# A change to a kernel

A Trainium2 kernel in Tile. Each change is traced through the code before it is run; then its result is given, and at the end why.

## The inputs

From the reference program:

~~~python
kernel_name = 'mk_seq_postln_d1_jaxref_r4_00c25b'
~~~

The reference program's inputs, by name, type and shape:

~~~text
L0_attn_hidden_states: float32 [8, 1024, 256]
L0_attn_Wq: float32 [256, 256]
L0_attn_bq: float32 [256]
L0_attn_Wk: float32 [256, 256]
L0_attn_bk: float32 [256]
L0_attn_Wv: float32 [256, 256]
L0_attn_bv: float32 [256]
L0_attn_Wo: float32 [256, 256]
L0_attn_bo: float32 [256]
L0_attn_gru_const: float32 [1, 16, 1, 1]
L0_attn_gru_W: float32 [8, 16]
L0_attn_gru_b: float32 [8]
L0_attn_rel_embed: float32 [80, 16]
L0_ffn_Wr: float32 [8, 256]
L0_ffn_W1: float32 [8, 256, 1024]
L0_ffn_b1: float32 [8, 1024]
L0_ffn_W2: float32 [8, 1024, 256]
L0_ffn_b2: float32 [8, 256]
L0_ffn_fw1: float32 [256, 1024]
L0_ffn_fb1: float32 [1024]
L0_ffn_fw2: float32 [1024, 256]
L0_ffn_fb2: float32 [256]
~~~

## The kernel

This version passes the check below. Parts that the changes do not touch are left out, as marked.

~~~python
import math
from contextlib import ExitStack
import numpy as np
import concourse.bass as bass
import concourse.tile as tile
from concourse import mybir
from concourse.masks import make_identity
from concourse._compat import with_exitstack
F32 = mybir.dt.float32
BF16 = mybir.dt.bfloat16
I32 = mybir.dt.int32
F32R = mybir.dt.float32r
AF = mybir.ActivationFunctionType
ALU = mybir.AluOpType
AX = mybir.AxisListType
PSUM = bass.MemoryType.PSUM
DRAM = bass.MemoryType.DRAM
P = 128
H, D = 16, 16
NG, HG = 4, 4
E = H * D
NE, TOP_K = 8, 2
FF = 1024
NBUCKET, MAX_DIST = 80, 200
CH = 512
REACH = 192
NEAR = 2
EDGE = (NEAR + 1) * P - 1
STRIP = 2 * EDGE + 2
WIN = P + 2 * REACH
HALF = P // 2
MWIN = (2 * NEAR + 1) * P - HALF
FAR_ROW, SHIFT_ROW = D, D + 8
PRODUCTS = ((0, 0), (0, 1), (0, 2), (1, 0), (1, 1), (2, 0))
R_FAR, R_SHIFT, R_ALL = 6 * D, 6 * D + 24, 6 * D + 26
HP = 2
LEAD = 21
SHIFT_AT = -LEAD % 16
DIVIDE_AT = 10
EPS = 1e-5
META = 5
M_TOK, M_PL, M_W = E, E + 1, E + 3
FAR_AWAY = 1 << 20
FULL, GRAN = 3, 256
def bucket_of(rel):
    rel = np.asarray(rel, np.int32)
    nb = NBUCKET // 2
    exact = nb // 2
    dist = np.abs(rel)
    large = np.log(np.maximum(dist, 1).astype(np.float32) / np.float32(exact))
    large = large / np.float32(math.log(MAX_DIST / exact)) * np.float32(nb - exact)
    large = np.minimum((np.float32(exact) + large).astype(np.int32), nb - 1)
    return (rel > 0) * nb + np.where(dist < exact, dist, large)
def capacity(tokens):
    return max(int(1.25 * (tokens * TOP_K / NE)), 4)
def fallback_rows(tokens):
    return max(-(-(tokens - capacity(tokens)) // P) * P, P)
@with_exitstack
def tile_attention_moe(
# ... lines 60 to 63 left out
    wk: bass.AP,
    wv: bass.AP,
    wo: bass.AP,
    bq: bass.AP,
# ... lines 68 to 73 left out
    rel: bass.AP,
    wr: bass.AP,
    w1: bass.AP,
    b1: bass.AP,
# ... lines 78 to 83 left out
):
    nc = tc.nc
    B, N, _ = x.shape
    T = B * N
    NI = N // P
    NCH = N // CH
    IPC = CH // P
    NK = E // P
    NF = FF // P
    CAP = capacity(T)
    assert CAP % P == 0 and N % CH == 0
    FB0 = NE * CAP
    ROWS = FB0 + fallback_rows(T)
    NT = T // P
    keep = ctx.enter_context(tc.tile_pool(name="keep", bufs=1))
    dram = ctx.enter_context(tc.tile_pool(name="dram", bufs=1, space=DRAM))
    xd = dram.tile([ROWS, E + META], F32, name="xd")
    yd = dram.tile([FB0 + 1, E], F32, name="yd")
    ident = keep.tile([P, P], F32, name="ident")
    make_identity(nc, ident)
    slot_i = [keep.tile([P, NT], I32, name=f"slot_i{k}") for k in range(TOP_K)]
    counts = keep.tile([P, NE + 1], I32, name="counts")
    neghalf = keep.tile([P, NI], F32, name="neghalf")
    nc.vector.memset(neghalf, -0.5)
    def layernorm(ypool, ys, outs, tag):
        n = len(ys)
        mv = ypool.tile([P, n, 2], F32, tag=f"mv{tag}", name="mv")
        for t, y in enumerate(ys):
            st = ypool.tile([P, 6], F32, tag=f"st{tag}", name="st")
            nc.vector.bn_stats(st, y)
            nc.vector.bn_aggr(mv[:, t, :], st)
        rstd = ypool.tile([P, n], F32, tag=f"rstd{tag}", name="rstd")
        nc.vector.tensor_scalar(rstd, mv[:, :, 1], EPS, None, ALU.add)
        rs = ypool.tile([P, n], F32, tag=f"rs{tag}", name="rs")
        nc.gpsimd.tensor_tensor(rs, rstd, neghalf[:, :n], ALU.pow)
        for t, (y, o) in enumerate(zip(ys, outs)):
            nc.vector.tensor_scalar(
                o, y, mv[:, t, 0:1], rs[:, t : t + 1], ALU.subtract, ALU.mult
            )
    with ExitStack() as at:
        cst = at.enter_context(tc.tile_pool(name="cst", bufs=1))
        perb = at.enter_context(tc.tile_pool(name="perb", bufs=2))
        once = at.enter_context(tc.tile_pool(name="once", bufs=1))
        work = at.enter_context(tc.tile_pool(name="work", bufs=2))
        rt = at.enter_context(tc.tile_pool(name="rt", bufs=1))
        ps_s = at.enter_context(tc.tile_pool(name="ps_s", bufs=2, space=PSUM))
        ps_m = at.enter_context(tc.tile_pool(name="ps_m", bufs=1, space=PSUM))
        ps_x = at.enter_context(tc.tile_pool(name="ps_x", bufs=1, space=PSUM))
        ps_o = at.enter_context(tc.tile_pool(name="ps_o", bufs=1, space=PSUM))
        UB = H // HP
        STEPS = NI * NCH
        UNITS = B * UB
        banks = [(ps_x, "bank")]
        def bank(name):
            pool, tag = banks[0]
            banks.append(banks.pop(0))
            return pool.tile([P, CH], F32, tag=tag, name=name)
        def load_x(b):
            xt = perb.tile([P, NI, E + META], F32, tag="xt", name=f"xt{b}")
            nc.sync.dma_start(
                out=xt[:, :, :E], in_=x[b].rearrange("(t p) e -> p t e", p=P)
            )
            batches[b].xt = xt
        def load_piece(b, n, tag="xp", bufs=3):
            xp = work.tile([P, 2, E], F32, tag=tag, name=f"xp{b}_{n}", bufs=bufs)
            nc.sync.dma_start(
                out=xp,
                in_=x[b, n * 2 * P : (n + 1) * 2 * P, :].rearrange(
                    "(t p) e -> p t e", p=P
                ),
            )
            return xp
        first_pieces = [load_piece(0, n) for n in range(3)]
        first_pieces.append(load_piece(0, 3, "rest", 2))
        emb = work.tile([NBUCKET, H], F32, tag="osb", name="emb", bufs=1)
        nc.sync.dma_start(out=emb, in_=rel)
        gb_ld = cst.tile([P, 2, 4], F32, name="gb_ld")
        nc.sync.dma_start(
            out=gb_ld.rearrange("p g o -> p (g o)"), in_=gru_b.to_broadcast([P, 8])
        )
        gw_ld = cst.tile([P, 2, 4], F32, name="gw_ld")
        nc.sync.dma_start(out=gw_ld.rearrange("p g o -> p (g o)"), in_=gru_w)
        gc_sb = cst.tile([P, H], F32, name="gc_sb")
        nc.sync.dma_start(out=gc_sb, in_=gru_c.to_broadcast([P, H]))
        wq_sb = cst.tile([P, NK, E], F32, name="wq_sb")
        wk_sb = cst.tile([P, NK, E], F32, name="wk_sb")
        bq_sb = cst.tile([P, NK], F32, name="bq_sb")
        bk_sb = cst.tile([P, NK], F32, name="bk_sb")
        for sb, src in ((wk_sb, wk), (wq_sb, wq)):
            for k in range(NK):
                nc.scalar.dma_start(
                    out=sb[:, k, :].rearrange("p (h d) -> p h d", d=D),
                    in_=src[k * P : (k + 1) * P, :].rearrange("p (h w) -> p h w", w=32)[
                        :, :, :D
                    ],
                )
        heads_b = dram.tile([2, H, D], F32, name="heads_b")
        nc.scalar.dma_start(
            out=heads_b[0], in_=kcl[8, :].rearrange("(h w) -> h w", w=32)[:, :D]
        )
        for g in range(H // HG):
            nc.scalar.dma_start(
                out=heads_b[1, g * HG : (g + 1) * HG, :],
                in_=bq[:, g].rearrange("(r w) -> r w", w=32)[:HG, :D],
            )
        for sb, which in ((bk_sb, 0), (bq_sb, 1)):
            nc.scalar.dma_start(
                out=sb,
                in_=heads_b[which].rearrange("h d -> (h d)").rearrange("(k p) -> p k", p=P),
            )
        wv_sb = cst.tile([P, NK, E], F32, name="wv_sb")
        wr_sb = cst.tile([P, NK, NE], F32, name="wr_sb")
        wo_sb = cst.tile([P, NK, E], F32, name="wo_sb")
        bo_sb = cst.tile([P, E], F32, name="bo_sb")
        bv_sb = cst.tile([P, E], F32, name="bv_sb")
        def later_weights():
            for sb, src in ((wv_sb, wv), (wr_sb, wr)):
                nc.sync.dma_start(out=sb, in_=src.rearrange("(k p) m -> p k m", p=P))
            nc.sync.dma_start(out=bv_sb, in_=bv.to_broadcast([P, E]))
            nc.sync.dma_start(out=bo_sb, in_=wo[D : D + 1, :].to_broadcast([P, E]))
            for h in range(H):
                k, r = divmod(h * D, P)
                nc.sync.dma_start(
                    out=wo_sb[r : r + D, k, :], in_=wo[h * 32 : h * 32 + D, :]
                )
        scale = 1.0 / math.sqrt(D)
        nc.vector.tensor_scalar(wq_sb, wq_sb, scale, None, ALU.mult)
        nc.vector.tensor_scalar(bq_sb, bq_sb, scale, None, ALU.mult)
        gs = cst.tile([P, 2], F32, name="gs")
        nc.vector.tensor_reduce(gs, gw_ld, AX.X, ALU.add)
        gb = cst.tile([P, 2], F32, name="gb")
        nc.vector.tensor_reduce(gb, gb_ld, AX.X, ALU.add)
        wg = cst.tile([P, NK, H, 2], F32, name="wg")
        nc.vector.tensor_copy(
            wg.rearrange("p k h g -> p (k h) g"),
            gs.unsqueeze(1).to_broadcast([P, NK * H, 2]),
        )
# ... lines 221 to 225 left out
        anti = cst.tile([P, P], F32, name="anti")
# ... lines 227 to 231 left out
        ones = cst.tile([P, P], F32, name="ones")
        nc.gpsimd.memset(ones, 1.0)
        later = cst.tile([P, P], F32, name="later")
# ... lines 235 to 239 left out
        sums = cst.tile([P, 4 * CH // 32], F32, name="sums")
        nc.vector.memset(sums[:32], 1.0)
        ones16 = cst.tile([P, P], BF16, name="ones16")
        nc.gpsimd.tensor_copy(ones16, ones)
        later16 = cst.tile([P, P], BF16, name="later16")
        nc.gpsimd.tensor_copy(later16, later)
        sel = cst.tile([12, 4, 32], BF16, name="sel")
# ... lines 247 to 252 left out
        rank = cst.tile([P, NE], F32, name="rank")
# ... lines 254 to 257 left out
        number = cst.tile([P, NI], F32, name="number")
# ... lines 259 to 262 left out
        stripd = dram.tile([H, STRIP], F32, name="stripd")
        stripb = dram.tile([2, H, STRIP], BF16, name="stripb")
        pe = bank("pe")
        nc.tensor.transpose(pe[:H, :NBUCKET], emb, ident[:NBUCKET, :NBUCKET])
        embT = cst.tile([H, NBUCKET], F32, name="embT")
        nc.vector.tensor_copy(embT, pe[:H, :NBUCKET])
        strip = work.tile([H, STRIP], F32, tag="bias", name="strip")
# ... lines 270 to 277 left out
        back = work.tile([H, STRIP], F32, tag="bias", name="back")
# ... lines 279 to 285 left out
        blocks = dram.tile([H, P, WIN], F32, name="blocks")
# ... lines 287 to 293 left out
        strip16 = work.tile([H, 2, STRIP], BF16, tag="biasb", name="strip16")
        nc.vector.memset(strip16, 0.0)
        nc.vector.tensor_copy(strip16[:, 0, : STRIP - HALF], strip[:, HALF:])
        nc.vector.tensor_tensor(
            strip16[:, 1, : STRIP - HALF], strip[:, : STRIP - HALF], strip[:, HALF:],
            ALU.subtract,
        )
        nc.sync.dma_start(out=stripb.rearrange("a h u -> h a u"), in_=strip16)
        far = bucket_of(np.arange(REACH + 1, N))
        farn = bucket_of(-np.arange(REACH + 1, N))
        assert len(set(far)) == 1 and len(set(farn)) == 1
        farb = cst.tile([P, 2, H], F32, name="farb")
        for side, bk in enumerate((int(farn[0]), int(far[0]))):
            nc.sync.dma_start(
                out=farb[:, side, :], in_=rel[bk : bk + 1, :].to_broadcast([P, H])
            )
        zero = cst.tile([P, 1, E + META], F32, name="zero")
        nc.gpsimd.memset(zero, 0.0)
        gd = [dram.tile([H, N], F32, name=f"gd{i}") for i in range(2)]
        qd = [dram.tile([3, E, N], BF16, name=f"qd{i}") for i in range(2)]
        kd = [dram.tile([3, E, N], BF16, name=f"kd{i}") for i in range(2)]
        dd = [dram.tile([3, E, N // 2], BF16, name=f"dd{i}") for i in range(2)]
        fd = [dram.tile([3, NI, H, N], BF16, name=f"fd{i}") for i in range(2)]
        eps_c = cst.tile([P, NI], F32, name="eps_c")
        nc.vector.memset(eps_c, EPS)
        zero16 = zero[:, 0, :E].bitcast(BF16)
        for t in fd:
            flat = t.rearrange("a j h n -> (a j h n)").rearrange(
# ... lines 322 to 326 left out
        QS = [cst.tile([R_ALL, HP, N], BF16, name=f"qs{i}") for i in range(3)]
        KS = [cst.tile([R_ALL, HP, N], BF16, name=f"ks{i}") for i in range(3)]
        KD = [cst.tile([R_SHIFT, HP, N // 2], BF16, name=f"ks_d{i}") for i in range(2)]
        pattern = once.tile([R_ALL, HP, N], F32, tag="oD", name="pattern")
# ... lines 331 to 334 left out
            for r in range(R_SHIFT, R_ALL):
                nc.sync.dma_start(out=pattern[r : r + 1, h, :], in_=kcr[8:9, :])
        assert B * NI <= 256
        incl = [cst.tile([P, NE + 1, NI], BF16, name=f"incl{i}") for i in range(2)]
        prefix = [cst.tile([P, 2 * NI], BF16, name=f"prefix{i}") for i in range(3)]
        for t in prefix:
            nc.vector.memset(t, 0.0)
        o_acc = ps_o.tile([P, CH], F32, name="o_acc")
        nc.vector.memset(o_acc, 0.0)
        later_weights()
        at.enter_context(tc.manual_schedule())
        def clearing():
            for rows in (xd[:, :], yd[1:, :]):
                per, width = rows.shape[0] // P, rows.shape[1]
                spread = rows.rearrange("(p n) e -> p n e", p=P)
                for lo in range(0, per, 4):
                    n = min(4, per - lo)
                    nc.sync.dma_start(
                        out=spread[:, lo : lo + n, :],
                        in_=zero[:, :, :width].to_broadcast([P, n, width]),
                    )
                    for _ in range(4):
                        yield
            nc.sync.dma_start(out=yd[0:1, :], in_=zero[0:1, 0, :E])
        def first_part(n, parts, rest):
            after(n, lambda: nc.scalar.copy(parts[:, 0, :], rest))
            after(n + 1, lambda: nc.gpsimd.tensor_tensor(
                rest, rest, parts[:, 0, :], ALU.subtract
            ))
        def second_part(n, parts, rest):
            after(n, lambda: nc.scalar.copy(parts[:, 1, :], rest))
            after(n + 1, lambda: nc.gpsimd.tensor_tensor(
                parts[:, 2, :], rest, parts[:, 1, :], ALU.subtract
            ))
        class Batch:
            pass
        def first_parts(parts, rest):
            nc.scalar.copy(parts[:, 0, :], rest)
            nc.gpsimd.tensor_tensor(rest, rest, parts[:, 0, :], ALU.subtract)
        def last_parts(parts, rest):
            nc.scalar.copy(parts[:, 1, :], rest)
            nc.gpsimd.tensor_tensor(parts[:, 2, :], rest, parts[:, 1, :], ALU.subtract)
        BANK, HELD, SLOW, FREE, ODD = range(5)
        waiting = []
        def after(n, what):
            waiting.append([n, what])
        def tick():
            for w in waiting:
                w[0] -= 1
            for w in [w for w in waiting if w[0] <= 0]:
                waiting.remove(w)
                w[1]()
        def prologue(b, pieces):
            me = batches[b]
            xT = once.tile([P, NK, N], F32, tag="xT", name=f"xT{b}")
            for n in range(NI // 2):
                yield BANK
                pt = bank("pt")
                ptv = pt.rearrange("p (k t n) -> p k t n", k=NK, t=2)
                for k in range(NK):
                    for t in range(2):
                        nc.tensor.transpose(
                            ptv[:, k, t, :], pieces[n][:, t, k * P : (k + 1) * P], ident
                        )
                yield HELD
                nc.scalar.copy(
                    xT[:, :, n * 2 * P : (n + 1) * 2 * P],
                    pt.rearrange("p (k n) -> p k n", k=NK),
                )
                if len(pieces) < NI // 2:
                    pieces.append(load_piece(b, len(pieces)))
            streams.start(gating(b, xT))
            yield from halves(b, xT, 0)
            v = perb.tile([P, NI, H, D + 1], F32, tag="v", name=f"v{b}")
            me.v = v
            nc.gpsimd.memset(v[:, :, :, D : D + 1], 1.0)
            for j in range(0, NI, 2):
                yield BANK
                pv = bank("pv")
                pvv = pv.rearrange("p (j e) -> p j e", j=2)
                for jj in range(2):
                    for k in range(NK):
                        nc.tensor.matmul(
                            pvv[:, jj, :],
                            xT[:, k, (j + jj) * P : (j + jj + 1) * P],
                            wv_sb[:, k, :],
                            start=(k == 0),
                            stop=(k == NK - 1),
                        )
                yield SLOW
                for jj in range(2):
                    nc.vector.tensor_tensor(
                        v[:, j + jj, :, 0:D],
                        pvv[:, jj, :].rearrange("p (h d) -> p h d", h=H),
                        bv_sb.rearrange("p (h d) -> p h d", h=H),
                        ALU.add,
                    )
            yield from halves(b, xT, 1)
        def gating(b, xT):
            me = batches[b]
            z = work.tile([P, NI, H, 2], F32, tag="z", name="z", bufs=1)
            for t in range(0, NI, 4):
                yield BANK
                pg = bank("pg")[:, : 8 * H].rearrange("p (t m) -> p t m", t=4)
                for tt in range(4):
                    for k in range(NK):
# ... lines 441 to 455 left out
            z = z.rearrange("p t h g -> p (t h) g")
            nc.scalar.activation(z, z, AF.Tanh, scale=0.5)
            yield FREE
            nc.gpsimd.tensor_scalar(z, z, 0.5, 0.5, ALU.mult, ALU.add)
            g3 = rt.tile([P, NI, 3, H], F32, tag="g", name="g")
# ... lines 461 to 474 left out
            yield BANK
            pr = bank("pr")
            nc.tensor.matmul(
                pr[:, : NI * H].rearrange("p (t h) -> p t h", t=NI), anti, g,
# ... lines 479 to 481 left out
            me.grev = rt.tile([P, NI, H], F32, tag="grev", name="grev", bufs=2)
            nc.scalar.copy(me.grev.rearrange("p t h -> p (t h)"), pr[:, : NI * H])
            for c in range(NCH):
                yield BANK
                pt = bank("pgt")[: 3 * H, :]
                for i in range(IPC):
                    nc.tensor.transpose(
# ... lines 489 to 493 left out
                gT = rt.tile([H, CH], F32, tag="gT", name="gT", bufs=2)
                nc.scalar.copy(gT, pt[:H, :])
                parts = work.tile([3 * H, 3, CH], BF16, tag="parts", name="parts", bufs=3)
                nc.scalar.copy(parts[:, 0, :], pt)
                yield SLOW
                rest = work.tile([3 * H, CH], F32, tag="rest", name="rest")
                nc.vector.tensor_tensor(rest, pt, parts[:, 0, :], ALU.subtract)
                def store(c=c, gT=gT, parts=parts):
                    nc.sync.dma_start(
# ... lines 503 to 520 left out
                second_part(1, parts, rest)
                after(3, store)
            def done():
                me.gated = True
            after(4, done)
        def halves(b, xT, m):
            me = batches[b]
            ms = slice(m * P, (m + 1) * P)
            for c in range(NCH):
                for w_sb, b_sb, dst in ((wk_sb, bk_sb, kd), (wq_sb, bq_sb, qd)):
                    yield BANK
                    cs = slice(c * CH, (c + 1) * CH)
                    bias = b_sb[:, m : m + 1]
                    pq = bank("pq")
                    for k in range(NK):
                        nc.tensor.matmul(
# ... lines 537 to 540 left out
                    parts = work.tile([P, 3, CH], BF16, tag="parts", name="parts", bufs=3)
                    nc.scalar.activation(
                        parts[:, 0, :], pq, AF.Identity, bias=bias, scale=1.0
                    )
                    pv = pq.rearrange("p (j a n) -> p j a n", a=2, n=HALF)
                    if dst is kd:
                        second = rt.tile([P, CH // 2], F32, tag="second", name="second")
                        sv = second.rearrange("p (j n) -> p j n", n=HALF)
                        nc.scalar.activation(
                            sv, pv[:, :, 1, :], AF.Identity, bias=bias, scale=1.0
                        )
                    yield SLOW
                    rest = work.tile([P, CH], F32, tag="rest", name="rest")
                    nc.vector.scalar_tensor_tensor(
                        rest, pq, bias, parts[:, 0, :], ALU.add, ALU.subtract
                    )
                    second_part(1, parts, rest)
                    after(3, lambda t=parts, dst=dst, cs=cs: nc.sync.dma_start(
                        out=dst[b % 2][:, ms, cs].rearrange("a r n -> r a n"), in_=t
                    ))
                    if dst is kd:
                        dif = rt.tile([P, CH // 2], F32, tag="dif", name="dif")
                        dparts = work.tile(
                            [P, 3, CH // 2], BF16, tag="dparts", name="dparts"
                        )
                        nc.vector.scalar_tensor_tensor(
                            dif.rearrange("p (j n) -> p j n", n=HALF),
                            pv[:, :, 0, :], bias, sv, ALU.add, ALU.subtract,
                        )
                        first_part(1, dparts, dif)
                        second_part(3, dparts, dif)
                        after(5, lambda t=dparts, c=c: nc.sync.dma_start(
                            out=dd[b % 2][
                                :, ms, c * (CH // 2) : (c + 1) * (CH // 2)
# ... lines 575 to 577 left out
            def done():
                me.rows = (m + 1) * P
            after(6, done)
        def add_bias(b, t):
            xt = batches[b].xt
            nc.gpsimd.tensor_tensor(
                xt[:, t : t + 2, :E], xt[:, t : t + 2, :E],
                bo_sb.unsqueeze(1).to_broadcast([P, 2, E]), ALU.add,
            )
        def epilogue(b, me):
# ... lines 588 to 605 left out
            mv = rt.tile([P, NI, 2], F32, tag="mva", name="mva")
            for t in range(NI):
                if t % 2 == 0:
                    yield FREE
                st = rt.tile([P, 6], F32, tag="sta", name="sta", bufs=2)
# ... lines 611 to 613 left out
            rs = rt.tile([P, NI], F32, tag="rsa", name="rsa")
            nc.gpsimd.tensor_tensor(rs, mv[:, :, 1], eps_c, ALU.add)
            nc.gpsimd.tensor_tensor(rs, rs, neghalf, ALU.pow)
            off = rt.tile([P, NI], F32, tag="offa", name="offa")
# ... lines 618 to 627 left out
            lg = rt.tile([P, NI, NE], F32, tag="lg", name="lg")
            for t in range(0, NI, 2):
# ... lines 630 to 638 left out
                x1T = rt.tile([P, 2, NK, P], F32, tag="x1T", name="x1T")
# ... lines 640 to 650 left out
            def small(tag, *shape):
                return rt.tile([P, *shape], F32, tag=tag, name=f"{tag}{b}")
            def over_e(a):
                return a.unsqueeze(2).to_broadcast([P, NI, NE])
# ... lines 655 to 707 left out
            def running(e):
                a, c = prefix[1][:, live], prefix[2][:, live]
                add(a, who, prefix[0][:, NI - 1 : 2 * NI - 1])
                add(c, a, prefix[1][:, NI - 2 : 2 * NI - 2])
                if b:
                    add(a, c, before[:, e, NI - 1 : NI].to_broadcast([P, NI]))
                    add(now[:, e, :], a, prefix[2][:, NI - 4 : 2 * NI - 4])
                else:
                    add(now[:, e, :], c, prefix[2][:, NI - 4 : 2 * NI - 4])
            def count(e):
                pc = bank("pc")[:, :NI]
                nc.tensor.matmul(pc, ones16, now[:, e, :], start=True, stop=False)
                nc.tensor.matmul(pc, later16, who, start=False, stop=True)
                return pc
# ... lines 722 to 777 left out
        def scatters(b, xt):
            for t in range(NI):
                col = b * NI + t
                for k in range(TOP_K):
                    yield ODD
                    nc.gpsimd.indirect_dma_start(
# ... lines 784 to 787 left out
                        in_=xt[:, t, :],
                        in_offset=None,
                    )
        batches = [Batch() for _ in range(B)]
        units = [Batch() for _ in range(UNITS)]
        def load_unit(u, which):
            b, hp = divmod(u, UB)
            assert batches[b].gated and batches[b].rows >= (hp + 1) * HP * D
            heads = slice(hp * HP * D, (hp + 1) * HP * D)
            if which == 2:
                nc.sync.dma_start(
                    out=QS[u % 3][R_FAR:R_SHIFT],
# ... lines 800 to 802 left out
                )
            src, dst = ((kd, KS[u % 3]), (dd, KD[u % 2]), (qd, QS[u % 3]))[which]
            for r, parts in enumerate(PRODUCTS):
                nc.sync.dma_start(
                    out=dst[r * D : (r + 1) * D],
                    in_=src[b % 2][parts[which != 2], heads, :].rearrange(
                        "(h d) n -> d h n", d=D
                    ),
                )
        def load_max_bias(u):
            hp = u % UB
            biasb = work.tile([P, HP * 2 * MWIN + HALF], BF16, tag="biasb", name=f"biasb{u}")
            view = biasb[:, : HP * 2 * MWIN].rearrange("p (h a u) -> p h a u", h=HP, a=2)
            sd = stripb[:, :, :]
            for a in range(2):
                nc.sync.dma_start(
                    out=view[:, :, a, :],
                    in_=bass.AP(
                        sd.tensor, sd.offset + (a * H + hp * HP) * STRIP,
                        [[1, P], [STRIP, HP], [1, MWIN]],
                    ),
                )
            units[u].biasb = biasb
        def clear_max_bias(u):
            view = units[u].biasb[:, : HP * 2 * MWIN].rearrange(
                "p (h a u) -> p h a u", h=HP, a=2
            )
            nc.gpsimd.memset(view[:HALF, :, :, :HALF], 0.0)
            nc.gpsimd.memset(view[HALF:, :, :, MWIN - HALF :], 0.0)
        def load_bias(u):
            hp = u % UB
            bias = work.tile([P, HP, WIN], F32, tag="bias", name=f"bias{u}")
            nc.sync.dma_start(
                out=bias,
                in_=blocks[hp * HP : (hp + 1) * HP, :, :].rearrange("h p u -> p h u"),
            )
            units[u].bias = bias
        SPLIT = 4
        def load_gates(u, which):
            b, hp = divmod(u, UB)
            lo, hi = (near(0)[0], near(SPLIT - 1)[1]) if which == 0 else (
                near(SPLIT)[0], near(NI - 1)[1]
            )
            gates = rt.tile([P, HP, hi - lo], F32, tag=f"gates{which}", name=f"gates{u}")
# ... lines 847 to 852 left out
            )
            if which == 0:
                units[u].gates, units[u].gb = {}, {}
            units[u].gates[which] = lo, gates
        def near(j):
            return max(j * P - REACH, 0), min((j + 1) * P + REACH, N)
        def gate_biases(u, j):
            me = units[u]
            lo, hi = near(j)
            off = lo - (j * P - REACH)
            at, gates = me.gates[int(j >= SPLIT)]
            gb_ = work.tile([P, HP, WIN], F32, tag="gb", name=f"gb{u}_{j}", bufs=4)
            nc.gpsimd.tensor_tensor(
                gb_[:, :, off : off + hi - lo],
                me.bias[:, :, off : off + hi - lo],
                gates[:, :, lo - at : hi - at],
                ALU.mult,
            )
            me.gb[j] = gb_
        def diagonal(u, i):
            b, hp = divmod(u, UB)
            dg = work.tile([P, HP, P], BF16, tag="dgb", name=f"dgb{u}_{i}", bufs=8)
            nc.gpsimd.tensor_tensor(
                dg,
                anti.unsqueeze(1).to_broadcast([P, HP, P]),
                batches[b].grev[:, i, hp * HP : (hp + 1) * HP]
                .unsqueeze(2)
                .to_broadcast([P, HP, P]),
                ALU.mult,
            )
            return dg
# ... lines 884 to 907 left out
        def max_first(m):
# ... lines 909 to 916 left out
            if n == 0:
                me.mh = rt.tile([P, HP, NI], F32, tag="mh", name=f"mh{u}", bufs=2)
            me.over = rt.tile([P, CH], F32, tag="over", name="over", bufs=2)
            pm = ps_m.tile([P, CH], F32, tag="pm1", name="pm1")
            half_scores(m, 1, pm)
            nc.scalar.activation(me.over, pm, AF.Relu)
        def max_second(m, common=False):
            pm = bank("pm") if common else ps_m.tile([P, CH], F32, tag="pm0", name="pm0")
            half_scores(m, 0, pm)
            units[m // STEPS].rest = pm
        def max_fold(m):
# ... lines 928 to 930 left out
            nc.vector.tensor_tensor_reduce(
                out=me.over,
                in0=me.rest,
                in1=me.over,
                scale=1.0,
                scalar=-3.0e38,
                op0=ALU.add,
# ... lines 938 to 940 left out
        def shift(u):
            me = units[u]
            pmr = bank("pmr")
            nc.tensor.transpose(
                pmr[: HP * NI, :P], me.mh.rearrange("p h i -> p (h i)"), ident
            )
            yield HELD
            rows = rt.tile([HP * NI, 2, P], BF16, tag="row", name=f"row{u}", bufs=2)
            nc.scalar.mul(rows[:, 0, :], pmr[: HP * NI, :P], -1.0)
            yield SLOW
            nc.vector.scalar_tensor_tensor(
                rows[:, 1, :], pmr[: HP * NI, :P], -1.0, rows[:, 0, :],
                ALU.mult, ALU.subtract,
            )
            def store():
                for a in range(2):
                    nc.sync.dma_start(
                        out=QS[u % 3][R_SHIFT + a : R_SHIFT + a + 1].rearrange(
                            "o h (i q) -> o (h i) q", q=P
                        ),
                        in_=rows[:, a, :],
                    )
            after(1, store)
        def scores(u, j, c):
            me = units[u]
            qs, ks = QS[u % 3], KS[u % 3]
            me.sc = ps_s.tile([P, HP, CH], F32, tag="sc", name=f"sc{u}_{j}")
            for h in range(HP):
                nc.tensor.matmul(
                    me.sc[:, h, :],
                    ks[:, h, j * P : (j + 1) * P],
                    qs[:, h, c * CH : (c + 1) * CH],
                    start=True,
                    stop=True,
                )
        def exps(u, j, c):
# ... lines 977 to 988 left out
            pr = work.tile([P, HP, CH], F32, tag="pr", name=f"pr{u}_{j}", bufs=5)
            nc.scalar.activation(pr, sc, AF.Exp)
            me.pr = (me.pr if c else []) + [pr]
        def products(u, j, prs):
            b, hp = divmod(u, UB)
            for c in range(NCH):
                for h in range(HP):
                    r = (c * HP + h) * 32
                    nc.tensor.matmul(
                        o_acc[r : r + D + 1, :],
                        batches[b].v[:, j, hp * HP + h, :],
                        prs[c][:, h, :],
                        start=(j == 0),
                        stop=(j == NI - 1),
                    )
        def take_outputs(u):
            me = units[u]
            me.osb = work.tile([P, CH], F32, tag="osb", name=f"osb{u}", bufs=1)
            nc.scalar.copy(me.osb, o_acc)
            def move_sums():
                for a in range(3):
                    nc.sync.dma_start(
                        out=sums[(a + 1) * 32 : (a + 2) * 32, :],
                        in_=me.osb[D::32, :].rearrange("r (p n) -> r p n", p=8),
                    )
            def first():
                nc.vector.reciprocal(sums, sums)
                me.rp = rt.tile([P, 4 * CH // 32], BF16, tag="rp", name=f"rp{u}")
                nc.vector.tensor_copy(me.rp, sums)
            def others():
                nc.vector.tensor_tensor(sums[64:], sums[64:], me.rp[64:], ALU.subtract)
                nc.vector.tensor_copy(me.rp[64:], sums[64:])
                nc.vector.tensor_tensor(me.rp[96:], sums[96:], me.rp[96:], ALU.subtract)
            def move_back():
                me.recs = rt.tile([12, CH], BF16, tag="recs", name=f"recs{u}")
                nc.sync.dma_start(
                    out=me.recs.rearrange("q (p n) -> q p n", p=8), in_=me.rp[32:]
                )
            after(1, move_sums)
            after(3, first)
            after(4, others)
            after(5, move_back)
        def divide(u):
            b, hp = divmod(u, UB)
            me = units[u]
            pb = bank("pb")
            nc.tensor.matmul(
                pb, sel.rearrange("p h m -> p (h m)"), me.recs, start=True, stop=True
            )
            yield SLOW
            nc.vector.tensor_tensor(me.osb, me.osb, pb, ALU.mult)
            def store():
                if hp == 0:
                    batches[b].oD = once.tile([P, NK, N], F32, tag="oD", name=f"oD{b}")
                oD = batches[b].oD
                k, r0 = divmod(hp * HP * D, P)
                for c in range(NCH):
                    for h in range(HP):
                        r = (c * HP + h) * 32
                        nc.sync.dma_start(
                            out=oD[r0 + h * D : r0 + (h + 1) * D, k, c * CH : (c + 1) * CH],
                            in_=me.osb[r : r + D, :],
                        )
            after(1, store)
        OVER = 5
        class Streams:
            def __init__(self):
                self.of = []
                self.own = []
                self.holder = None
                self.read = None
                self.moved = []
            def start(self, *gens):
                started = ([g, next(g, OVER)] for g in gens)
                self.of = self.of + [st for st in started if st[1] != OVER]
            def go(self, st):
                st[1] = next(st[0], OVER)
                self.moved.append(st)
                self.holder = st if st[1] in (HELD, SLOW) else None
            def held(self):
                self.moved = []
                self.read = None
                if self.holder:
                    self.read = self.holder[1]
                    self.go(self.holder)
            def free(self, odd=True):
                tick()
                for st in list(self.of):
                    if (st[1] == FREE or odd and st[1] == ODD) and st not in self.moved:
                        holder = self.holder
                        self.go(st)
                        self.holder = holder
                self.of = [st for st in self.of if st[1] != OVER]
            def bank(self, others=True):
                if self.holder:
                    return
                if self.own:
                    self.go([self.own.pop(0), BANK])
                    return
                for st in self.of:
                    if others and st[1] == BANK and st not in self.moved:
                        self.go(st)
                        self.of.sort(key=lambda x: x is st)
                        break
            def step(self):
                self.held()
                self.free()
                self.bank()
            def drain(self):
                while self.of or self.own or self.holder or waiting:
                    self.step()
        streams = Streams()
        for u in range(2):
            load_max_bias(u)
        load_bias(0)
        batches[0].rows, batches[0].gated = 0, False
        streams.start(prologue(0, first_pieces))
        while batches[0].rows < P or not batches[0].gated:
            streams.step()
        for t in KS:
            nc.gpsimd.tensor_copy(t[R_FAR:], pattern[R_FAR:])
        for t in KD:
            nc.gpsimd.memset(t[R_FAR:], 0.0)
        clear = clearing()
        for u in range(2):
            for which in range(3):
                load_unit(u, which)
            clear_max_bias(u)
        for which in range(2):
            load_gates(0, which)
        for m in range(LEAD):
            if m:
                max_fold(m - 1)
            if m == STEPS:
                streams.drain()
                streams.own.append(shift(0))
            streams.held()
            max_first(m)
            streams.free()
            streams.bank()
            max_second(m)
        streams.drain()
        for j in range(2):
            gate_biases(0, j)
        G = UNITS * STEPS
        def rows(b):
            yield FREE
            load_x(b)
            for _ in range(3):
                yield FREE
            for t in range(0, NI, 2):
                if t % 4 == 0:
                    yield FREE
                add_bias(b, t)
        def begin(b):
            if b + 1 < B:
                batches[b + 1].rows, batches[b + 1].gated = 0, False
                yield FREE
                pieces = [load_piece(b + 1, n) for n in range(3)]
                yield FREE
                yield FREE
                yield from prologue(b + 1, pieces)
        for g in range(G + 12):
            u, s = divmod(g, STEPS)
            j, c = divmod(s, NCH)
            b, sb = divmod(g, UB * STEPS)
            m = g + LEAD
            if g < G:
                if sb == 14:
                    assert not streams.of or streams.of[0][0].__name__ == "scatters"
                    if b:
                        streams.start(epilogue(b - 1, batches[b - 1]))
                    streams.start(begin(b))
                if sb == 60:
                    streams.start(rows(b))
                if u + 2 < UNITS:
                    for which, at_ in enumerate((3, 4, 6)):
                        if s == at_:
                            load_unit(u + 2, which)
                    if s == 1:
                        load_max_bias(u + 2)
                    if s == 7:
                        clear_max_bias(u + 2)
                if u + 1 < UNITS:
                    if s == 0:
                        load_bias(u + 1)
                    for which, at_ in enumerate((8, 15)):
                        if s == at_:
                            load_gates(u + 1, which)
                if m <= G:
                    max_fold(m - 1)
# ... lines 1180 to 1189 left out
            if c == 1 and g < G:
                prs = units[u].pr
            if u and s == DIVIDE_AT:
                streams.own.append(divide(u - 1))
            if s == SHIFT_AT and u + 1 < UNITS:
                streams.own.append(shift(u + 1))
            behind = c == 0 and streams.read == SLOW
            others = s + 1 != SHIFT_AT
            if not behind:
                streams.bank(others)
            if m < G and g < G:
                max_second(m, c == 0 and not behind and not streams.holder)
            if behind:
                streams.bank(others)
            if g < G and c == 0:
                gu, gj = divmod(g // 2 + 2, NI)
                if gu < UNITS:
                    gate_biases(gu, gj)
            if u and s == 1:
                take_outputs(u - 1)
            next(clear, None)
        banks += [(ps_m, "pm0"), (ps_m, "pm1")]
        streams.start(epilogue(B - 1, batches[B - 1]))
        streams.drain()
    with ExitStack() as ex:
        wpool = ex.enter_context(tc.tile_pool(name="wpool", bufs=2))
        tok = ex.enter_context(tc.tile_pool(name="tok", bufs=4))
        hid = ex.enter_context(tc.tile_pool(name="hid", bufs=2))
        sm = ex.enter_context(tc.tile_pool(name="sm", bufs=3))
        ps_t = ex.enter_context(tc.tile_pool(name="ps_t", bufs=2, space=PSUM))
        ps_h = ex.enter_context(tc.tile_pool(name="ps_h", bufs=4, space=PSUM))
        ps_y = ex.enter_context(tc.tile_pool(name="ps_y", bufs=2, space=PSUM))
        b1_sb = wpool.tile([P, NE + 1, NF], F32, name="b1_sb", bufs=1)
        nc.sync.dma_start(out=b1_sb, in_=b1)
        place1 = wpool.tile([P, IPC], F32, name="place1", bufs=1)
# ... lines 1225 to 1229 left out
        def load_rows(row, size, tag="xs", bufs=3):
            xs = tok.tile(
                [P, size // P, E + META], F32, tag=tag, name=f"xs{row}", bufs=bufs
            )
            nc.sync.dma_start(
                out=xs,
                in_=xd[row : row + size, :].rearrange("(t p) e -> p t e", p=P),
            )
            return xs
        def chunk(e, row, size, xs, w1_sb, w2_sb, b2_sb):
            n = size // P
            xsT = hid.tile([P, NK, CH], F32, tag="xsT", name=f"xsT{row}")
            for k in range(NK):
                pt = ps_t.tile([P, CH], F32, tag="pt", name=f"pt{row}_{k}")
                for t in range(n):
                    nc.tensor.transpose(
                        pt[:, t * P : (t + 1) * P], xs[:, t, k * P : (k + 1) * P], ident
                    )
                nc.scalar.copy(xsT[:, k, :size], pt[:, :size])
            def small(tag, dt=F32):
                return sm.tile([P, IPC], dt, tag=tag, name=f"{tag}{row}")[:, :n]
            ends = []
            for k in range(TOP_K):
                end = small(f"end{k}")
                nc.vector.scalar_tensor_tensor(
                    end, xs[:, :n, M_PL + k], float(row), place1[:, :n],
                    ALU.subtract, ALU.is_equal,
                )
                if e < NE:
# ... lines 1259 to 1270 left out
            )
            nc.vector.tensor_scalar(dst, dst, float(FAR_AWAY), None, ALU.add)
            dst_i = small("dst_i", I32)
            nc.vector.tensor_copy(dst_i, dst)
            if e < NE:
                def pick(tag, a, b_):
                    t0, t1 = small(tag), small(tag + "t")
                    nc.vector.tensor_tensor(t0, ends[0], a, ALU.mult)
                    nc.vector.tensor_tensor(t1, ends[1], b_, ALU.mult)
                    nc.vector.tensor_tensor(t0, t0, t1, ALU.add)
                    return t0
# ... lines 1282 to 1286 left out
                for t in range(n):
                    gy = sm.tile([P, E], F32, tag="gy", name=f"gy{row}_{t}", bufs=4)
                    nc.gpsimd.indirect_dma_start(
                        out=gy,
                        out_offset=None,
                        in_=yd[:, :],
                        in_offset=bass.IndirectOffsetOnAxis(ap=oth_i[:, t : t + 1], axis=0),
# ... lines 1294 to 1298 left out
            hT = hid.tile([P, NF, CH], F32, tag="hT", name=f"hT{row}")
            for f in range(NF):
                ph = ps_h.tile([P, CH], F32, tag="ph", name=f"ph{row}_{f}")
# ... lines 1302 to 1309 left out
                nc.scalar.activation(
                    hT[:, f, :size], ph[:, :size], AF.Gelu, bias=b1_sb[:, e, f : f + 1],
                    scale=1.0,
                )
            ys = tok.tile([P, IPC, E], F32, tag="ys", name=f"ys{row}")
            for t in range(n):
                py = ps_y.tile([P, E], F32, tag="py", name=f"py{row}_{t}")
# ... lines 1317 to 1328 left out
                o = tok.tile([P, E], F32, tag="o", name=f"o{row}_{t}", bufs=4)
# ... lines 1330 to 1337 left out
                nc.gpsimd.indirect_dma_start(
                    out=of,
                    out_offset=bass.IndirectOffsetOnAxis(ap=dst_i[:, t : t + 1], axis=0),
                    in_=o,
                    in_offset=None,
                    bounds_check=T - 1,
                    oob_is_err=False,
                )
        def weights(e, s1, s2, sb):
            w1_sb = wpool.tile([P, NK, FF], F32, tag="w1", name=f"w1_{e}")
            w2_sb = wpool.tile([P, NF, E], F32, tag="w2", name=f"w2_{e}")
            b2_sb = wpool.tile([P, E], F32, tag="b2", name=f"b2_{e}")
            nc.scalar.dma_start(out=w1_sb, in_=s1.rearrange("(k p) f -> p k f", p=P))
            nc.scalar.dma_start(out=w2_sb, in_=s2.rearrange("(f p) e -> p f e", p=P))
            nc.scalar.dma_start(out=b2_sb, in_=sb.to_broadcast([P, E]))
            return w1_sb, w2_sb, b2_sb
        def expert_weights(e):
            if e < NE:
                return weights(e, w1[e], w2[e], b2[e : e + 1, :])
            return weights(NE, fw1, fw2, fb2)
        def some_chunks(e, off, sizes, count, xs, ws):
            with tc.If(count > off):
                n = sizes[0] // P
                chunk(e, e * CAP + off, sizes[0], xs[:, :n], *ws)
                if sizes[1:]:
                    some_chunks(e, off + sizes[0], sizes[1:], count, xs[:, n:], ws)
# ... lines 1364 to 1366 left out
        for e in range(NE):
            count = nc.values_load(counts[0:1, e : e + 1])
            for c in range(FULL):
                if c < FULL - 1:
                    then = load_rows(e * CAP + (c + 1) * CH, CH)
                else:
                    then = load_rows(e * CAP + FULL * CH, rest, "xr", 1)
                    first = load_rows((e + 1) * CAP, CH)
                chunk(e, e * CAP + c * CH, CH, xs, *ws)
                if c == 0:
                    ahead = expert_weights(e + 1)
                xs = then
            some_chunks(e, FULL * CH, [GRAN] * (rest // GRAN), count, xs, ws)
            ws, xs = ahead, first
        count = nc.values_load(counts[0:1, NE : NE + 1])
        with tc.If(count > 0):
# ... lines 1383 to 1388 left out
def laid_out(inputs):
    i = {k.split("_", 2)[2] if k.startswith("L0_") else k: np.asarray(v) for k, v in inputs.items()}
    def padded(wT):
        w = np.zeros((E, H, 32), wT.dtype)
        w[:, :, :D] = wT.reshape(E, H, D)
        return w.reshape(E, H * 32)
# ... lines 1395 to 1407 left out
    kcr[8] = 1
    b1 = np.concatenate([i["b1"], i["fb1"][None]]).reshape(NE + 1, FF // P, P)
    laid = {
        "x": i["hidden_states"],
        "wq": padded(i["Wq"].T),
        "wk": padded(i["Wk"].T),
        "wv": i["Wv"].T,
        "wo": wo.reshape(H * 32, E),
        "bq": bq.reshape(NG, P).T,
        "kcl": kcl.reshape(9, H * 32),
        "kcr": kcr,
        "bv": i["bv"][None],
        "gru_w": np.tile(i["gru_W"].T, (P // D, 1)),
        "gru_b": i["gru_b"][None],
        "gru_c": i["gru_const"].reshape(1, H),
        "rel": i["rel_embed"],
        "wr": i["Wr"].T,
        "w1": i["W1"],
        "b1": b1.transpose(2, 0, 1),
# ... lines 1427 to 1429 left out
        "fw2": i["fw2"],
        "fb2": i["fb2"][None],
    }
    return {f"in_{k}_dram": np.ascontiguousarray(v) for k, v in laid.items()}
def kernel(**inputs):
# ... lines 1435 to 1439 left out
    args = [
        nc.dram_tensor(name, a.shape, mybir.dt.from_np(a.dtype), kind="ExternalInput").ap()
# ... lines 1442 to 1444 left out
    args.append(nc.dram_tensor("out_0_dram", shape, F32, kind="ExternalOutput").ap())
# ... lines 1446 to 1450 left out
~~~

## The check

Each version is built for the chip and then run in the instruction-level simulator with its race detector on. The run must end, and the outputs must be finite and agree with the reference within bounds. A version can fail by a data race, a semaphore race, a deadlock, NaN or inf, wrong values, a read of memory that it has not written, or a refusal by the build. The simulator fills memory that was never written with NaN and refuses most reads of bytes that still belong to an earlier tile. Tile gives a tile its slot at its first write; tiles of one tag take their slots in the order in which the code first writes them, while other ready work may be reordered; a deadlock over slots is found when the kernel is built. The race detector takes semaphore waits and drains, with what follows from them, as order. Queue order serves between TensorE's matmuls and transposes, except in the row-tile case below; on another engine it does not order a compute instruction's write after an earlier compute instruction's read, whatever the distance. It also counts as data races, when nothing orders them, two engines on one PSUM bank and 32-partition quadrant, reads included; two matmuls from different row tiles of one tiling mode into one bank and quadrant; and two Pool instructions in which different Q7 cores both read or both write the same 16 partitions, the cores being counted from each operand's start partition. A wait on an engine's compute instruction covers its earlier compute instructions. Most reads of SBUF or PSUM bytes last written under another tensor's name are refused, padding included.

## Change 1, to the kernel above

~~~diff
--- before.py
+++ after.py
@@ -36,7 +36,7 @@
 HP = 2
 LEAD = 21
 SHIFT_AT = -LEAD % 16
-DIVIDE_AT = 10
+DIVIDE_AT = 12
 EPS = 1e-5
 META = 5
 M_TOK, M_PL, M_W = E, E + 1, E + 3
@@ -155,6 +155,8 @@
             return xp
         first_pieces = [load_piece(0, n) for n in range(3)]
         first_pieces.append(load_piece(0, 3, "rest", 2))
+        zero = cst.tile([P, 1, E + META], F32, name="zero")
+        nc.gpsimd.memset(zero, 0.0)
         emb = work.tile([NBUCKET, H], F32, tag="osb", name="emb", bufs=1)
         nc.sync.dma_start(out=emb, in_=rel)
         gb_ld = cst.tile([P, 2, 4], F32, name="gb_ld")
@@ -186,20 +188,16 @@
                 out=heads_b[1, g * HG : (g + 1) * HG, :],
                 in_=bq[:, g].rearrange("(r w) -> r w", w=32)[:HG, :D],
             )
-        for sb, which in ((bk_sb, 0), (bq_sb, 1)):
-            nc.scalar.dma_start(
-                out=sb,
-                in_=heads_b[which].rearrange("h d -> (h d)").rearrange("(k p) -> p k", p=P),
-            )
         wv_sb = cst.tile([P, NK, E], F32, name="wv_sb")
         wr_sb = cst.tile([P, NK, NE], F32, name="wr_sb")
         wo_sb = cst.tile([P, NK, E], F32, name="wo_sb")
         bo_sb = cst.tile([P, E], F32, name="bo_sb")
         bv_sb = cst.tile([P, E], F32, name="bv_sb")
         def later_weights():
-            for sb, src in ((wv_sb, wv), (wr_sb, wr)):
-                nc.sync.dma_start(out=sb, in_=src.rearrange("(k p) m -> p k m", p=P))
+            nc.sync.dma_start(out=wv_sb, in_=wv.rearrange("(k p) m -> p k m", p=P))
             nc.sync.dma_start(out=bv_sb, in_=bv.to_broadcast([P, E]))
+        def last_weights():
+            nc.sync.dma_start(out=wr_sb, in_=wr.rearrange("(k p) m -> p k m", p=P))
             nc.sync.dma_start(out=bo_sb, in_=wo[D : D + 1, :].to_broadcast([P, E]))
             for h in range(H):
                 k, r = divmod(h * D, P)
@@ -208,7 +206,6 @@
                 )
         scale = 1.0 / math.sqrt(D)
         nc.vector.tensor_scalar(wq_sb, wq_sb, scale, None, ALU.mult)
-        nc.vector.tensor_scalar(bq_sb, bq_sb, scale, None, ALU.mult)
         gs = cst.tile([P, 2], F32, name="gs")
         nc.vector.tensor_reduce(gs, gw_ld, AX.X, ALU.add)
         gb = cst.tile([P, 2], F32, name="gb")
@@ -307,8 +304,11 @@
             nc.sync.dma_start(
                 out=farb[:, side, :], in_=rel[bk : bk + 1, :].to_broadcast([P, H])
             )
-        zero = cst.tile([P, 1, E + META], F32, name="zero")
-        nc.gpsimd.memset(zero, 0.0)
+        for sb, which in ((bk_sb, 0), (bq_sb, 1)):
+            nc.sync.dma_start(
+                out=sb,
+                in_=heads_b[which].rearrange("h d -> (h d)").rearrange("(k p) -> p k", p=P),
+            )
         gd = [dram.tile([H, N], F32, name=f"gd{i}") for i in range(2)]
         qd = [dram.tile([3, E, N], BF16, name=f"qd{i}") for i in range(2)]
         kd = [dram.tile([3, E, N], BF16, name=f"kd{i}") for i in range(2)]
@@ -341,6 +341,7 @@
             nc.vector.memset(t, 0.0)
         o_acc = ps_o.tile([P, CH], F32, name="o_acc")
         nc.vector.memset(o_acc, 0.0)
+        nc.vector.tensor_scalar(bq_sb, bq_sb, scale, None, ALU.mult)
         later_weights()
         at.enter_context(tc.manual_schedule())
         def clearing():
@@ -1012,22 +1013,22 @@
                         in_=me.osb[D::32, :].rearrange("r (p n) -> r p n", p=8),
                     )
             def first():
-                nc.vector.reciprocal(sums, sums)
                 me.rp = rt.tile([P, 4 * CH // 32], BF16, tag="rp", name=f"rp{u}")
-                nc.vector.tensor_copy(me.rp, sums)
+                nc.scalar.copy(me.rp, sums)
+                nc.gpsimd.tensor_tensor(sums[64:], sums[64:], me.rp[64:], ALU.subtract)
             def others():
-                nc.vector.tensor_tensor(sums[64:], sums[64:], me.rp[64:], ALU.subtract)
-                nc.vector.tensor_copy(me.rp[64:], sums[64:])
-                nc.vector.tensor_tensor(me.rp[96:], sums[96:], me.rp[96:], ALU.subtract)
+                nc.scalar.copy(me.rp[64:], sums[64:])
+                nc.gpsimd.tensor_tensor(me.rp[96:], sums[96:], me.rp[96:], ALU.subtract)
             def move_back():
                 me.recs = rt.tile([12, CH], BF16, tag="recs", name=f"recs{u}")
                 nc.sync.dma_start(
                     out=me.recs.rearrange("q (p n) -> q p n", p=8), in_=me.rp[32:]
                 )
             after(1, move_sums)
-            after(3, first)
-            after(4, others)
-            after(5, move_back)
+            after(3, lambda: nc.vector.reciprocal(sums, sums))
+            after(4, first)
+            after(5, others)
+            after(8, move_back)
         def divide(u):
             b, hp = divmod(u, UB)
             me = units[u]
@@ -1102,6 +1103,8 @@
             load_max_bias(u)
         load_bias(0)
         batches[0].rows, batches[0].gated = 0, False
+        own_banks = [(ps_m, "pm0"), (ps_m, "pm1")]
+        banks += own_banks
         streams.start(prologue(0, first_pieces))
         while batches[0].rows < P or not batches[0].gated:
             streams.step()
@@ -1109,6 +1112,7 @@
             nc.gpsimd.tensor_copy(t[R_FAR:], pattern[R_FAR:])
         for t in KD:
             nc.gpsimd.memset(t[R_FAR:], 0.0)
+        banks = [(ps_x, "bank")]
         clear = clearing()
         for u in range(2):
             for which in range(3):
@@ -1128,6 +1132,7 @@
             streams.bank()
             max_second(m)
         streams.drain()
+        last_weights()
         for j in range(2):
             gate_biases(0, j)
         G = UNITS * STEPS
@@ -1148,7 +1153,7 @@
                 yield FREE
                 yield FREE
                 yield from prologue(b + 1, pieces)
-        for g in range(G + 12):
+        for g in range(G + DIVIDE_AT + 2):
             u, s = divmod(g, STEPS)
             j, c = divmod(s, NCH)
             b, sb = divmod(g, UB * STEPS)
@@ -1208,7 +1213,7 @@
             if u and s == 1:
                 take_outputs(u - 1)
             next(clear, None)
-        banks += [(ps_m, "pm0"), (ps_m, "pm1")]
+        banks += own_banks
         streams.start(epilogue(B - 1, batches[B - 1]))
         streams.drain()
     with ExitStack() as ex:
~~~

### Trace

1. Hunks in order.
 - `DIVIDE_AT` 10 → 12.
 - `zero` and its Pool memset move up, before `emb`.
 - The `bk_sb`/`bq_sb` loads leave the scalar queue. `later_weights` keeps `wv_sb` and `bv_sb`; `last_weights` takes `wr_sb`, `bo_sb`, `wo_sb`.
 - The scaling of `bq_sb` leaves its old place.
 - The `bk_sb`/`bq_sb` loads reappear on sync after `farb`.
 - The `bq_sb` scaling reappears after the `o_acc` memset.
 - `take_outputs`: apart from the reciprocal, the `sums`/`rp` arithmetic moves to ScalarE and Pool; ticks are now 3, 4, 5, 8.
 - `own_banks` (tags pm0, pm1) joins `banks` for the first prologue; `banks` is then reset to one bank.
 - `last_weights()` runs after the LEAD loop.
 - The main loop runs to `G + DIVIDE_AT + 2`, and the tail reuses `own_banks`.

2. Sizes. `o_acc` rows `(c * HP + h) * 32` fill 128 for NCH = 2, so N = 1024, NI = 8, NK = 2, STEPS = 16, UB = 8, SHIFT_AT = 11. PSUM: ps_s 2 x 2 banks, ps_m 2, ps_x 1, ps_o 1, which is 8. No new tag appears, so the total is unchanged.

3. `zero`: written by `nc.gpsimd.memset(zero, 0.0)`. Its printed readers, `zero16` and `clearing`, come later. The tile name and shape are unchanged.

4. Biases. `heads_b` is written by scalar DMAs and read by sync DMAs into `bk_sb` and `bq_sb`. The Trainium skill's DMA page says a dependent DMA needs the first one's completion semaphore, whatever the queue. `heads_b` is a DRAM pool tile, so that wait is derived from its access history. Then `tensor_scalar(bq_sb, bq_sb, scale, ...)` runs once, after the load and before `halves` reads `bias`. The scaling is neither doubled nor lost.

5. Late weights. Is any of the three read before `last_weights()`? `bo_sb` is read by `add_bias`, reached from `rows(b)` at sb == 60. In the code shown, `wr_sb` and `wo_sb` have no reader before the epilogue, which starts at sb == 14 for b > 0. `wv_sb` and `bv_sb` feed `v` in prologue 0, and `later_weights()` still loads them first. The gating matmul lines are left out; the `wg` tile is built for them separately. All printed uses follow their writes.

6. Python binding. `banks = [(ps_x, "bank")]` is in the same function scope as the first assignment, so the closure `bank` sees the new list. `own_banks` is a separate list, and rotation of `banks` does not alter it.

7. Can a prologue tile in pm1 or pm0 still be unread when `max_first(0)` asks for that slot? Each engine now follows program order, so a reader issued after the new writer, behind work on its own engine that needs that write, would be a slot cycle. Between the exit of the `while` and `max_first(0)` stands one `streams.held()`. A holder at SLOW has its last read issued there; a holder at HELD on a two-phase tile would only reach SLOW, which would be the danger.

8. Running the prologue by hand, with one held phase per gating bank in the left-out lines as an assumption.
 - Steps 1 to 8: four transposes, bank then HELD. At step 8 gating starts and takes a bank.
 - Steps 9 to 20: four `halves` units (HELD, SLOW), with gating's banks between them. `halves(b, xT, 0)` ends in `held()` at step 20, so `after(6, done)` fires at step 25.
 - Gating ends about step 23, and its `after(4, done)` fires about step 26.
 - From step 23 the prologue is in the `v` loop: bank at 23, read at 24, bank at 25, read at 26.
 The exit comes after step 26 with no holder. A shift of a few steps still lands in the four `v` units, whose only state is SLOW, and SLOW is finished by the `held()` before `max_first(0)`. The exact step rests on left-out gating lines; nothing printed puts a HELD two-phase tile at the exit.

9. After the reset and until the tail, new stream banks come only from ps_x. A stream's older tile there is read before the next stream bank, since `bank` returns while `self.holder` is set. The pm0 and pm1 tiles of the prologue are ordinary pool tiles with the same tag and shape as those of `max_first` and `max_second`, so releases order the reuse.

10. Output chain. `take_outputs(u-1)` runs at the end of s = 1. With one tick per step: `move_sums` s = 2, reciprocal s = 4, `first` s = 5, `others` s = 6, `move_back` s = 9. The first operation on `recs` by PE is at s >= 12. Arithmetic: rp = bf16(r); sums[64:] = r - rp; rp[64:] = bf16(of that); rp[96:] = sums[96:] - rp[96:]. These are the three parts as before, in the same order. `sums[:32]` stays 1 under the reciprocal.

11. Legality: ScalarE and Pool operands are all in SBUF, with starts 0, 64 and 96. A bf16 output from a Pool subtract is an SBUF write, so the PSUM width rule is irrelevant.

12. Pool cores. The first subtract has cores 0-3 on partitions 64-127; the second has cores 0-1 on 96-127, so partitions 96-127 change core and `sums[96:]` is read after being written. The Trainium skill's GPSIMD page warns that consecutive Pool instructions are no barrier between cores. Here `nc.scalar.copy(me.rp[64:], sums[64:])` waits for the first subtract, and the second subtract reads that copy's `rp[96:]`, so it waits for ScalarE. The chain Pool → ScalarE → Pool orders them. For full-width neighbours such as `gate_biases`, the existing `view[HALF:]` memset and `pattern[R_FAR:]` copy show the same partition offset beside full-width Pool work, though that is support rather than proof.

13. Divide against shift. At s = 11 `shift` takes the bank (HELD); s = 12 SLOW, so `divide` waits in `own`; s = 13 shift ends and divide writes `pb`; s = 14 `held()` multiplies, and the tick in `free` issues `store`. Next `take_outputs` writes `osb` (bufs = 1) at s = 17, after that store. At s = 12 the holder makes `common` false; at s = 14 `behind` is true, so `max_second` uses pm0. The ps_x slot is never asked for twice.

14. Is oD complete for `epilogue(b - 1)`, started at sb == 14? `start` runs only to the first yield, and the oD reads are in left-out lines. If that yield is BANK, the same step does held, free (store), then bank, so the store precedes. This is exact, with no spare step. A new oD tile for batch b is now first written at sb = 30, later than before, which eases its slot.

15. The divide now costs other streams about one bank step per unit. The `load_unit` assertion for batch b+1 falls at sb = 99 and needs only gating and the first `halves`, started at sb = 14. The rest has the whole 128 steps.

16. Tail: g reaches G + 13, so s = 12 banks the last divide and s = 13 reads it; `drain` also ticks before it banks. The final epilogue follows the store.

17. Weighing: no certain fault was found. The residual risks are the exit state of step 8 (deadlock), the exact fit of step 14, and Pool neighbours. The riskiest new access is the Pool read of `sums[96:]` by other cores, closed by `nc.scalar.copy(me.rp[64:], sums[64:])`. The forecast is a pass.

Verdict before the run: it passes the check (chance of passing: 76 in 100).

### Result

The version passed the check. It also gave the right result on a Trainium2 chip.

## Why change 1 passed

A near version read memory that it had not written, or went out of bounds:

~~~text
RuntimeError: Attempt to read data for sbuf tensor oD7_25632 (id: 3979) accessed memory that's potentially conflicting with
  - oD6_22239 (line 1043, id: 3454)
~~~

From that version to this one:

~~~diff
--- before.py
+++ after.py
@@ -1154,5 +1154,5 @@
                 yield FREE
                 yield from prologue(b + 1, pieces)
-        for g in range(G + 12):
+        for g in range(G + DIVIDE_AT + 2):
             u, s = divmod(g, STEPS)
             j, c = divmod(s, NCH)
~~~

The easiest place to break was the end of the last unit. The code's own rule decides the case: `if u and s == DIVIDE_AT` queues `divide(u - 1)`. With `DIVIDE_AT = 12` the last unit's divide therefore needs g = G + 12, and `for g in range(G + DIVIDE_AT + 2)` ends at G + 13. At s = 12 no shift holds the bank, because `u + 1 < UNITS` is false, so the divide writes `pb`. At s = 13 `held()` multiplies `osb`. Its `after(1, store)` fires on a tick, in the loop or in `drain()`, before the last epilogue banks anything.

The near version stopped at `range(G + 12)`, whose last g is G + 11 with s = 11. That divide is never queued, and `drain()` cannot supply it. The last head pair's rows of `oD7` in the second k block are then never stored. `oD` has one slot (`once`, bufs = 1), so those bytes still belong to `oD6`, which is the pair the message names. The passing kernel before the change used `DIVIDE_AT = 10`, where 12 extra trips reached s = 10 and s = 11. A chip has no ownership check; there the stale rows would likely give wrong values in the last batch (not run).

The trace in hindsight. The forecast was right. Step 16 decided it: "s = 12 banks the last divide and s = 13 reads it".

No printed line shows a step of the trace to be false, but step 8 rests on lines that are left out. The printed lines of `halves` yield `BANK` and `SLOW`; whether it also yields `HELD`, as the step says, lies in left-out lines 537 to 540. The count to step 26 assumed the left-out gating lines. What the printed code shows is that the `while` exits only once gating is done and `halves(b, xT, 0)` has finished, and that the units of the `v` loop, which come next, yield only `BANK` and `SLOW`. If the exit falls in that loop, as the step forecasts, one `held()` suffices.

Step 14 rested on the epilogue's left-out first yield. The pass settles that doubt and the deadlock doubt for the simulator, and the chip result was right.

To carry over. When a constant that schedules work inside a software-pipelined loop is raised, recount the extra trips after the last unit: the last trip must reach the step that queues the work, and what remains must be something the drain can finish.
